# A change to a kernel

A Trainium2 kernel in Tile for eight cores. Each change is traced through the code before it is run; then its result is given, and at the end why.

## The inputs

From the reference program:

~~~python
kernel_name = 'mk_vit_tower_d1_tok_img1024_r4_df9e49'
~~~

The reference program's inputs, by name, type and shape, before any split over the cores:

~~~text
x: bfloat16 [64, 3, 224, 224]
L0_tok_W: bfloat16 [256, 768]
L0_tok_b: bfloat16 [256]
L0_attn_log_A: bfloat16 [256]
L0_attn_W_B: bfloat16 [256, 256]
L0_attn_b_B: bfloat16 [256]
L0_attn_W_C: bfloat16 [256, 256]
L0_attn_b_C: bfloat16 [256]
L0_attn_W_D: bfloat16 [256, 256]
L0_attn_b_D: bfloat16 [256]
L0_attn_log_dt: bfloat16 [1]
L0_ffn_in_proj_w: bfloat16 [768, 256]
L0_ffn_in_proj_b: bfloat16 [768]
L0_ffn_out_proj_w: bfloat16 [256, 256]
L0_ffn_out_proj_b: bfloat16 [256]
L0_ffn_ln1_g: bfloat16 [256]
L0_ffn_ln1_b: bfloat16 [256]
L0_ffn_ln2_g: bfloat16 [256]
L0_ffn_ln2_b: bfloat16 [256]
L0_ffn_wg: bfloat16 [256, 8]
L0_ffn_w1: bfloat16 [8, 256, 1024]
L0_ffn_b1: bfloat16 [8, 1024]
L0_ffn_w2: bfloat16 [8, 1024, 256]
L0_ffn_b2: bfloat16 [8, 256]
~~~

## The kernel

This version passes the check below.

~~~python
import numpy as np
import concourse.bass as bass
import concourse.tile as tile
from concourse import mybir
from concourse.libnrt import ArmIdentity, PhysicalAddress, get_dma_mask_from_physical
from concourse.kernels.custom_comms.mesh import (
    tile_mesh_allgather_device,
    tile_mesh_alltoall_device,
)
F32, F16, BF = mybir.dt.float32, mybir.dt.float16, mybir.dt.bfloat16
AF, ALU, AX = mybir.ActivationFunctionType, mybir.AluOpType, mybir.AxisListType
G8 = [list(range(8))]
CAP, NT, NC, NP, NQ = 1568, 196, 26, 13, 208
EPS = 1e-5
GROUPS = [(0, 2), (2, 5), (5, 9), (9, 13)]
FIN = [(0, 2), (2, 5), (5, 9), (9, 11), (11, 13)]
def input_shard_spec():
    ax = ("core_a", "core_b", "hbm")
    return {
        "x": (ax, None, None, None),
        "L0_ffn_w1": (ax, None, None),
        "L0_ffn_b1": (ax, None),
        "L0_ffn_w2": (ax, None, None),
        "L0_ffn_b2": (ax, None),
    }
def _consts():
    k = np.arange(128)[:, None]
    m = np.arange(128)[None, :]
    ident = k == m
    row = (k % 64) == (m % 64)
    first = row & (k < 64) & (m >= 64)
    tri = (k < 64) & (k < m % 64)
    dup = (k < 64) & (k == m % 64)
    blk = (k // 64) == (m // 64)
    e01 = (k < 2) & (m >= 0)
    f16 = np.concatenate([ident, row, first, tri, dup, blk, e01, e01, e01, e01], 1).astype(np.float16)
    tab = np.zeros((8, 32), np.float32)
    for c in range(8):
        tab[c, 0:13] = [1.0 if 26 * c + 2 * t < NT else 0.0 for t in range(13)]
        tab[c, 16:24] = [1.0 if cc < c else 0.0 for cc in range(8)]
    return f16, tab
def kernel(tc, ins, outs):
    nc = tc.nc
    V, S, P, T, Q = nc.vector, nc.scalar, nc.gpsimd, nc.tensor, nc.sync
    ins = {k: v[:] for k, v in ins.items()}
    out = outs[0][:]
    big_np, tab_np = _consts()
    big_d = nc.inline_tensor(big_np, name="cst_big")
    tab_d = nc.inline_tensor(tab_np, name="cst_tab")
    hsnd = nc.dram_tensor("hsnd", [8, 8, NC, 256], BF)
    hrcv = nc.dram_tensor("hrcv", [8, 8, NC, 256], BF)
    gdr = nc.dram_tensor("gdr", [4, 32, 128], F16)
    pid = nc.sync.partition_id()
    with tc.sbuf_pool(name="const", bufs=1) as cp:
        A = tc.tile_pool(name="pa", bufs=1)
        ap_ = A.__enter__()
        big = cp.tile([128, 1280], F16, name="big")
        Q.dma_start(out=big[:, 0:128], in_=big_d[:, 0:128])
        x = ins["x"]
        xt = [ap_.tile([126, 3584], BF, name=f"X{t}") for t in range(3)]
        def load_x(t):
            n = 3 if t < 2 else 2
            xsrc = x[3 * t:3 * t + n].rearrange("i c (gh pr) w -> (i c gh) (pr w)", pr=16)
            for h in range(2):
                Q.dma_start(out=xt[t][0:n * 42, h * 1792:(h + 1) * 1792], in_=xsrc[:, h * 1792:(h + 1) * 1792])
        def load_rows(name, key, rows, pool=cp):
            t = pool.tile([128, rows // 128, ins[key].shape[-1]], BF, name=name)
            Q.dma_start(out=t[:], in_=ins[key].rearrange("(h p) k -> p h k", p=128))
            return t
        br = cp.tile([128, 4, 256], BF, name="br")
        P.memset(br[:], 0.0)
        def brow(slot, r, key):
            Q.dma_start(out=br[r:r + 1, slot, :], in_=ins[key].unsqueeze(0))
        def col(name, key, n):
            t = cp.tile([128, n // 128], BF, name=name)
            src = ins[key]
            src = src if src.ndim == 1 else src[0]
            Q.dma_start(out=t[:], in_=src.rearrange("(h p) -> p h", p=128))
            return t
        def bcast(name, key, n):
            t = cp.tile([128, n], BF, name=name)
            Q.dma_start(out=t[:], in_=ins[key].unsqueeze(0).partition_broadcast(128))
            return t
        Wsb = load_rows("Wsb", "L0_tok_W", 256, ap_)
        load_x(0)
        brow(0, 0, "L0_tok_b")
        Q.dma_start(out=big[:, 128:1280], in_=big_d[:, 128:1280])
        load_x(1)
        WB = load_rows("WB", "L0_attn_W_B", 256, ap_)
        WD = load_rows("WD", "L0_attn_W_D", 256, ap_)
        WC = load_rows("WC", "L0_attn_W_C", 256, ap_)
        brow(1, 0, "L0_attn_b_B")
        brow(2, 0, "L0_attn_b_C")
        brow(2, 1, "L0_attn_b_D")
        ldt = bcast("ldt", "L0_attn_log_dt", 1)
        lAc = col("lAc", "L0_attn_log_A", 256)
        load_x(2)
        WI = load_rows("WI", "L0_ffn_in_proj_w", 768, ap_)
        WO = load_rows("WO", "L0_ffn_out_proj_w", 256, ap_)
        WG = load_rows("WG", "L0_ffn_wg", 256)
        w1 = ap_.tile([128, 2, 1024], BF, name="w1")
        Q.dma_start(out=w1[:], in_=ins["L0_ffn_w1"][0].rearrange("(h p) k -> p h k", p=128))
        w2 = ap_.tile([128, 8, 256], BF, name="w2")
        Q.dma_start(out=w2[:], in_=ins["L0_ffn_w2"][0].rearrange("(h p) k -> p h k", p=128))
        inb = col("inb", "L0_ffn_in_proj_b", 768)
        g1c = col("g1c", "L0_ffn_ln1_g", 256)
        b1nc = col("b1nc", "L0_ffn_ln1_b", 256)
        brow(3, 0, "L0_ffn_out_proj_b")
        eb1 = col("eb1", "L0_ffn_b1", 1024)
        eb2 = col("eb2", "L0_ffn_b2", 256)
        g1b = bcast("g1b", "L0_ffn_ln1_g", 256)
        b1b = bcast("b1b", "L0_ffn_ln1_b", 256)
        g2b = bcast("g2b", "L0_ffn_ln2_g", 256)
        b2b = bcast("b2b", "L0_ffn_ln2_b", 256)
        tab = cp.tile([128, 32], F32, name="tab")
        Q.dma_start(out=tab[:], in_=tab_d[bass.ds(pid, 1), :].partition_broadcast(128))
        ident = big[:, 0:128]
        mrow = big[:, 128:256]
        mfirst = big[:, 256:384]
        mtri = big[:, 384:512]
        mdup = big[:, 512:640]
        e01 = big[:, 768:1280]
        identb = cp.tile([128, 128], BF, name="identb")
        V.tensor_copy(out=identb[:], in_=ident)
        nidentb = cp.tile([128, 128], BF, name="nidentb")
        V.tensor_scalar(nidentb[:], ident, -1.0, None, op0=ALU.mult)
        mh = cp.tile([128, 4], F32, name="mh")
        V.memset(mh[:], -0.5)
        def ln_scalars(pool, mv, n, w, tag, std=None):
            r = pool.tile([128, 3, 4], F32, tag=tag, name=tag)
            V.tensor_scalar(r[:n, 2, 0:w], mv[:, :, 1], EPS, None, op0=ALU.add)
            P.tensor_tensor(out=r[:n, 0, 0:w], in0=r[:n, 2, 0:w], in1=mh[:n, 0:w], op=ALU.pow)
            V.scalar_tensor_tensor(r[:n, 1, 0:w], mv[:, :, 0], -1.0, r[:n, 0, 0:w], op0=ALU.mult, op1=ALU.mult)
            if std is not None:
                V.tensor_tensor(out=std, in0=r[:n, 2, 0:w], in1=r[:n, 0, 0:w], op=ALU.mult)
            return r
        Vb = cp.tile([128, NC, 2, 128], F16, name="Vb")
        P.memset(Vb[:], 0.0)
        oh = cp.tile([128, 16, 8], F16, name="oh")
        pref = cp.tile([128, 8], F32, name="pref")
        for e in range(8):
            P.memset(pref[:, e:e + 1], float(8 - e))
        gmp = []
        for g in range(4):
            gt = cp.tile([128, 16, 8], F16, name=f"gmp{g}")
            P.memset(gt[:], 0.0)
            gmp.append(gt)
        zr = cp.tile([128, 64, 2, NC], F16, name="zr")
        hh = cp.tile([128, NP, 256], BF, name="hh")
        W12 = cp.tile([128, 8, 514], F16, name="W12")
        WIT = cp.tile([128, 2, 768], BF, name="WIT")
        WOT = cp.tile([128, 2, 256], BF, name="WOT")
        wgs = cp.tile([128, 2, 8], F16, name="wgs")
        wgb = cp.tile([128, 8], F32, name="wgb")
        B12 = cp.tile([128, 4, 256], F16, name="B12")
        OBR = cp.tile([128, 256], F16, name="OBR")
        QT = cp.tile([128, 2, NP * 128], F16, name="QT")
        KT = cp.tile([128, 2, NP * 128], F16, name="KT")
        inb32 = cp.tile([128, 6], F32, name="inb32")
        g1c32 = cp.tile([128, 2], F32, name="g1c32")
        with tc.psum_pool(name="psa", bufs=3) as ps, tc.tile_pool(name="wk", bufs=3) as wp:
            def tp(dt=BF):
                return ps.tile([128, 1024], dt, tag="tp", name="tp")
            def mm():
                return ps.tile([128, 512], F32, tag="mm", name="mm", bufs=5)
            WT = ap_.tile([128, 3, 2, 256], BF, name="WT")
            XT = ap_.tile([128, 2, 4768], BF, name="XT")
            V.memset(XT[:, :, 4704:4768], 0.0)
            for q, js in ((0, (0, 1)), (1, (2,))):
                t = tp()
                for a, j in enumerate(js):
                    for h in range(2):
                        for e in range(2):
                            o = ((a * 2 + h) * 2 + e) * 128
                            T.transpose(t[:, o:o + 128], Wsb[:, e, j * 256 + h * 128:j * 256 + h * 128 + 128], identb[:])
                S.copy(out=WT[:, js[0]:js[-1] + 1].rearrange("p j h e -> p (j h e)"), in_=t[:, 0:len(js) * 512])
            XR = []
            for t in range(3):
                n = 126 if t < 2 else 84
                xr = ap_.tile([126, 2, 14, 128], BF, name=f"XR{t}")
                for h in range(2):
                    V.tensor_copy(out=xr[:n, h].rearrange("p g (r c) -> p g r c", r=8),
                                  in_=xt[t][:n, h * 1792:(h + 1) * 1792].rearrange("p (r g c) -> p g r c", r=8, g=14))
                XR.append(xr)
            def patches(t, h):
                n = 126 if t < 2 else 84
                for b in range(2):
                    pt = tp()
                    for w in range(7):
                        T.transpose(pt[:, w * n:(w + 1) * n], XR[t][:n, h, b * 7 + w, :], identb[:n, :n])
                    dst = XT[:, h, t * 1764:t * 1764 + n * 14].rearrange("p (a g) -> p a g", g=14)[:, :, b * 7:b * 7 + 7]
                    (V.tensor_copy if b and t == 0 else S.copy)(out=dst, in_=pt[:, 0:7 * n].rearrange("p (g a) -> p a g", g=7))
            def transposed(dst, src, ro, scale=None):
                for k in range(2):
                    pt = tp()
                    for r in range(ro):
                        T.transpose(pt[:, r * 128:(r + 1) * 128], src[:, r, k * 128:(k + 1) * 128], identb[:])
                    if scale is not None:
                        V.tensor_scalar(dst[:, k, :], pt[:, :ro * 128], scale, None, op0=ALU.mult)
                    else:
                        S.copy(out=dst[:, k, :], in_=pt[:, :ro * 128])
            WBT = ap_.tile([128, 2, 256], BF, name="WBT")
            WDT = ap_.tile([128, 2, 256], BF, name="WDT")
            WCT = ap_.tile([128, 2, 256], F16, name="WCT")
            coef = ap_.tile([128, 2, 2 * NQ], F32, name="coef")
            dt = cp.tile([128, 1], F32, name="dt")
            Ab = cp.tile([128, 2], F32, name="Ab")
            def ssm_weights():
                S.activation(out=dt[:], in_=ldt[:], func=AF.Exp)
                S.activation(out=Ab[:], in_=lAc[:], func=AF.Exp)
                V.tensor_scalar(Ab[:], Ab[:], dt[:], None, op0=ALU.mult)
                S.activation(out=Ab[:], in_=Ab[:], func=AF.Exp, scale=-1.0)
                P.memset(coef[:], 0.0)
                for h in range(2):
                    for i in range(2):
                        c = coef[:, h, i * NQ + 1:(i + 1) * NQ]
                        V.tensor_scalar(c, c, Ab[:, h:h + 1], None, op0=ALU.add)
                transposed(WBT, WB, 2)
                transposed(WDT, WD, 2)
                transposed(WCT, WC, 2, dt[:])
            u = ap_.tile([104, 8, 2, 256], F16, name="u")
            st1 = ap_.tile([104, 8, 2, 2], F32, name="st1")
            std1 = ap_.tile([104, 8, 2], F32, name="std1")
            dstd = ap_.tile([104, 8, 2, 104], F16, name="dstd")
            uT = ap_.tile([128, 2, 8, NQ], F16, name="uT")
            xs = ap_.tile([128, 2, 8, NQ], F16, name="xs")
            zsend = ap_.tile([128, 8, 8, 2, NC], F16, name="zsend")
            hs = ap_.tile([104, 8, 2, 256], BF, name="hs")
            def stats(dst_mv, src, n):
                b6 = wp.tile([128, 6], F32, tag="b6", name="b6", bufs=4)
                V.bn_stats(out=b6[:n, :], in_=src)
                V.bn_aggr(out=dst_mv, in_=b6[:n, :])
            def embed_a(img):
                m = mm()
                for hf in range(2):
                    o = m[:104, hf * 256:(hf + 1) * 256]
                    T.matmul(o, lhsT=e01[:, 0:104], rhs=br[:, 0, :], start=True, stop=False)
                    for k in range(6):
                        j, h = k % 3, k // 3
                        c0 = img * 588 + hf * 312 + j
                        T.matmul(o, lhsT=XT[:, h, c0:c0 + 310:3], rhs=WT[:, j, h, :], start=False, stop=(k == 5))
                for hf in range(2):
                    o = m[:104, hf * 256:(hf + 1) * 256]
                    stats(st1[:, img, hf, :], o, 104)
                r = ln_scalars(wp, st1[:, img], 104, 2, "ra", std1[:, img, :])
                for hf in range(2):
                    S.activation(out=u[:, img, hf, :], in_=m[:104, hf * 256:(hf + 1) * 256], func=AF.Identity, scale=r[:104, 0, hf:hf + 1], bias=r[:104, 1, hf:hf + 1])
                for hf in range(2):
                    P.tensor_scalar(dstd[:, img, hf, :], ident[:104, :104], std1[:, img, hf:hf + 1], None, op0=ALU.mult)
            def embed_b(img):
                t = tp(F16)
                for k in range(2):
                    for hf in range(2):
                        T.transpose(t[:, k * NQ + hf * 104:k * NQ + hf * 104 + 104], u[:, img, hf, k * 128:(k + 1) * 128], ident[:104, :104])
                V.tensor_copy(out=uT[:, :, img, :], in_=t[:, 0:2 * NQ].rearrange("p (k n) -> p k n", k=2))
            def scan(b):
                for h in range(2):
                    m = mm()
                    T.matmul(m[:, 0:2 * NQ], lhsT=br[:, 1, h * 128:(h + 1) * 128], rhs=e01[:, 0:2 * NQ], start=True, stop=False)
                    for k in range(2):
                        T.matmul(m[:, 0:2 * NQ], lhsT=WBT[:, k, h * 128:(h + 1) * 128], rhs=uT[:, k, 2 * b:2 * b + 2, :].rearrange("p a n -> p (a n)"), start=False, stop=(k == 1))
                    V.tensor_tensor_scan(out=xs[:, h, 2 * b:2 * b + 2, :].rearrange("p a n -> p (a n)"), data0=coef[:, h, :], data1=m[:, 0:2 * NQ], initial=0.0, op0=ALU.mult, op1=ALU.add)
            ZS = {}
            def out_a(img):
                m = mm()
                mv = wp.tile([104, 2, 2], F32, tag="mv", name="mv")
                for hf in range(2):
                    o = m[:104, hf * 256:(hf + 1) * 256]
                    n0 = hf * 104
                    T.matmul(o, lhsT=e01[:, 0:104], rhs=br[:, 2, :], start=True, stop=False)
                    T.matmul(o, lhsT=dstd[:, img, hf, :], rhs=u[:, img, hf, :], start=False, stop=False)
                    for k in range(2):
                        T.matmul(o, lhsT=uT[:, k, img, n0:n0 + 104], rhs=WDT[:, k, :], start=False, stop=False)
                    for k in range(2):
                        T.matmul(o, lhsT=xs[:, k, img, n0:n0 + 104], rhs=WCT[:, k, :], start=False, stop=(k == 1))
                for hf in range(2):
                    stats(mv[:, hf, :], m[:104, hf * 256:(hf + 1) * 256], 104)
                r = ln_scalars(wp, mv[:], 104, 2, "ra")
                zs = wp.tile([104, 2, 256], F16, tag="zs", name="zs")
                for hf in range(2):
                    S.activation(out=zs[:, hf, :], in_=m[:104, hf * 256:(hf + 1) * 256], func=AF.Identity, scale=r[:104, 0, hf:hf + 1], bias=r[:104, 1, hf:hf + 1])
                for hf in range(2):
                    S.activation(out=hs[:, img, hf, :], in_=m[:104, hf * 256:(hf + 1) * 256], func=AF.Identity, bias=st1[:, img, hf, 0:1])
                    Q.dma_start(out=hsnd[4 * hf:4 * hf + 4, img], in_=hs[:, img, hf, :])
                ZS[img] = zs
            def out_b(img):
                zs = ZS[img]
                tt = tp(F16)
                for k in range(2):
                    for hf in range(2):
                        T.transpose(tt[:, k * NQ + hf * 104:k * NQ + hf * 104 + 104], zs[:, hf, k * 128:(k + 1) * 128], ident[:104, :104])
                V.tensor_copy(out=zsend[:, :, img].rearrange("p c k n -> p k c n"), in_=tt[:, 0:2 * NQ].rearrange("p (k c n) -> p k c n", k=2, c=8))
            w12m = ap_.tile([128, 514], F16, name="w12m")
            w1T = ap_.tile([128, 8, 256], BF, name="w1T")
            def merged_a():
                for q in range(2):
                    t = tp()
                    for k in range(2):
                        for f in range(4):
                            T.transpose(t[:, f * 256 + k * 128:f * 256 + k * 128 + 128], w1[:, k, (q * 4 + f) * 128:(q * 4 + f + 1) * 128], identb[:])
                    S.copy(out=w1T[:, q * 4:q * 4 + 4, :].rearrange("p f d -> p (f d)"), in_=t[:])
            def merged_b():
                for k in range(2):
                    m = mm()
                    for f in range(8):
                        T.matmul(m[:, 0:256], lhsT=w1T[:, f, k * 128:(k + 1) * 128], rhs=w2[:, f, :], start=(f == 0), stop=(f == 7))
                    V.tensor_scalar(w12m[:, k * 256:(k + 1) * 256], m[:, 0:256], g1c32[:, k:k + 1], None, op0=ALU.mult)
                hb = mm()
                for f in range(8):
                    for k in range(2):
                        T.matmul(hb[:, f:f + 1], lhsT=w1[:, k, f * 128:(f + 1) * 128], rhs=b1nc[:, k:k + 1], start=(k == 0), stop=(k == 1))
                hbT = ap_.tile([128, 8], BF, name="hbT")
                V.tensor_tensor(out=hbT[:], in0=hb[:, 0:8], in1=eb1[:], op=ALU.add)
                for d in range(2):
                    for f in range(8):
                        T.matmul(hb[:, 16 + d:17 + d], lhsT=w2[:, f, d * 128:(d + 1) * 128], rhs=hbT[:, f:f + 1], start=(f == 0), stop=(f == 7))
                V.tensor_tensor(out=w12m[:, 512:514], in0=hb[:, 16:18], in1=eb2[:], op=ALU.add)
            def attention_weights():
                V.tensor_copy(out=inb32[:], in_=inb[:])
                V.tensor_copy(out=g1c32[:], in_=g1c[:])
                m = mm()
                T.matmul(m[:, 0:256], lhsT=e01[:, 0:128], rhs=br[:, 3, :], start=True, stop=False)
                for k in range(2):
                    T.matmul(m[:, 0:256], lhsT=inb[:, 4 + k:5 + k].to_broadcast([128, 128]), rhs=WOT[:, k, :], start=False, stop=(k == 1))
                S.copy(out=OBR[:], in_=m[:, 0:256])
                for k in range(2):
                    V.tensor_scalar(wgs[:, k, :], WG[:, k, :], g1c32[:, k:k + 1], None, op0=ALU.mult)
                m = mm()
                for k in range(2):
                    T.matmul(m[:, 0:8], lhsT=b1nc[:, k:k + 1].to_broadcast([128, 128]), rhs=WG[:, k, :], start=(k == 0), stop=(k == 1))
                V.tensor_copy(out=wgb[:], in_=m[:, 0:8])
            with tc.manual_schedule(engines={mybir.EngineType.PE}):
                patches(0, 0)
                patches(0, 1)
                for n in range(8):
                    embed_a(n)
                    if n == 0:
                        ssm_weights()
                    if n < 2:
                        patches(1, n)
                    elif 3 <= n < 5:
                        patches(2, n - 3)
                    if n >= 1:
                        embed_b(n - 1)
                    if n >= 5:
                        out_b(n - 5)
                    if n >= 3:
                        out_a(n - 3)
                    if n == 5:
                        transposed(WOT, WO, 2)
                    if n >= 2 and n % 2 == 0:
                        scan(n // 2 - 1)
                out_a(5)
                embed_b(7)
                out_b(3)
                scan(3)
                transposed(WIT, WI, 6)
                out_b(4)
                attention_weights()
                out_a(6)
                out_a(7)
                out_b(5)
                merged_a()
                out_b(6)
                out_b(7)
                merged_b()
            tile_mesh_alltoall_device(tc, zr[:].rearrange("p (r l) k n -> p r (l k n)", r=8), zsend[:].rearrange("p c l k n -> p c (l k n)"), replica_groups=G8)
            tile_mesh_allgather_device(tc, W12[:], w12m[:], "R p f -> S p R f", replica_groups=G8)
            hin, hout = hsnd[:].rearrange("s l n d -> s (l n d)"), hrcv[:].rearrange("s l n d -> s (l n d)")
            tile_mesh_alltoall_device(tc, hout, hin, "R S F -> S R F", replica_groups=G8)
            for n2 in range(2):
                Q.dma_start(out=hh[n2 * 64:n2 * 64 + 64], in_=hrcv[:].rearrange("r l (t two) d -> two (r l) t d", two=2)[n2])
        A.__exit__(None, None, None)
        with tc.tile_pool(name="pc", bufs=1) as cc, tc.tile_pool(name="wc", bufs=2) as wc, tc.psum_pool(name="psc", bufs=2) as ps:
            def tp16():
                return ps.tile([128, 1024], F16, tag="tp", name="tp16")
            def mm():
                return ps.tile([128, 512], F32, tag="mm", name="mm", bufs=4)
            z1T = cc.tile([128, NP, 2, 128], F16, name="z1T")
            y1 = cc.tile([128, NP, 256], F16, name="y1")
            moe = cc.tile([128, NP, 256], F16, name="moe")
            b12t = cc.tile([128, 2, 4, 128], F16, name="b12t")
            P.memset(b12t[:], 0.0)
            def expert_bias():
                for d in range(2):
                    for t in range(4):
                        P.tensor_copy(out=b12t[:, d, t, t * 8:t * 8 + 8], in_=W12[:, :, 512 + d])
                bt = tp16()
                for t in range(4):
                    for d in range(2):
                        T.transpose(bt[:, t * 256 + d * 128:t * 256 + d * 128 + 128], b12t[:, d, t, :], ident)
                S.copy(out=B12[:].rearrange("p t d -> p (t d)"), in_=bt[:])
            def inputs(g):
                a, b = GROUPS[g]
                np_ = b - a
                W = np_ * 128
                cols = slice(a * 128, b * 128)
                zv = zr[:].rearrange("p l k n -> p k n l")
                for dst, f0, eng in ((QT, 0, 0), (KT, 2, 1)):
                    for f in range(2):
                        m = mm()
                        for k in range(2):
                            T.matmul(m[:, 0:W], lhsT=WIT[:, k, (f0 + f) * 128:(f0 + f + 1) * 128], rhs=zv[:, k, 2 * a:2 * b], start=(k == 0), stop=(k == 1))
                        if eng == 0 or f == 1:
                            S.activation(out=dst[:, f, cols], in_=m[:, 0:W], func=AF.Identity, bias=inb32[:, f0 + f:f0 + f + 1])
                        else:
                            V.tensor_scalar(dst[:, f, cols], m[:, 0:W], inb32[:, f0 + f:f0 + f + 1], None, op0=ALU.add)
                for n0 in range(2 * a, 2 * b, 4):
                    nn = min(4, 2 * b - n0)
                    m = mm()
                    for n in range(nn):
                        for h2 in range(2):
                            for k in range(2):
                                T.matmul(m[h2 * 64:h2 * 64 + 64, n * 128:(n + 1) * 128], lhsT=zr[:, :, k, n0 + n],
                                         rhs=WIT[:, k, 512:768].rearrange("p (a h d) -> p h a d", a=2, h=2)[:, h2], start=(k == 0), stop=(k == 1))
                    for h2 in range(2):
                        pr = slice(h2 * 64, h2 * 64 + 64)
                        (S.copy if h2 else V.tensor_copy)(out=Vb[pr, n0:n0 + nn, :, h2 * 64:h2 * 64 + 64], in_=m[pr, 0:nn * 128].rearrange("p (n a d) -> p n a d", n=nn, a=2))
            def scores(g):
                a, b = GROUPS[g]
                np_ = b - a
                W = np_ * 128
                sc = ps.tile([128, 2, 512], F32, tag="sc", name="sc", bufs=1)
                for t in range(np_):
                    for n2 in range(2):
                        c0 = (a + t) * 128 + n2 * 64
                        for hp in range(2):
                            for h2 in range(2):
                                pr = slice(h2 * 64, h2 * 64 + 64)
                                T.matmul(sc[n2 * 64:n2 * 64 + 64, h2, (t * 2 + hp) * 64:(t * 2 + hp) * 64 + 64], lhsT=QT[pr, hp, c0:c0 + 64], rhs=KT[pr, hp, c0:c0 + 64], start=True, stop=True)
                mx = wc.tile([128, 2, 8], F32, tag="mx", name="mx")
                sv = sc[:, :, 0:W].rearrange("p h (a m) -> p h a m", m=64)
                V.tensor_reduce(out=mx[:, :, 0:2 * np_], in_=sv, axis=AX.X, op=ALU.max)
                sub = wc.tile([128, 2, 512], F32, tag="sub", name="sub", bufs=1)
                V.tensor_tensor(out=sub[:, :, 0:W].rearrange("p h (a m) -> p h a m", m=64), in0=sv, in1=mx[:, :, 0:2 * np_].unsqueeze(3).to_broadcast([128, 2, 2 * np_, 64]), op=ALU.subtract)
                ex = wc.tile([128, 8, 2, 64], F16, tag="ex", name="ex")
                S.activation(out=ex[:, 0:2 * np_].rearrange("p a h m -> p h a m"), in_=sub[:, :, 0:W].rearrange("p h (a m) -> p h a m", m=64), func=AF.Exp, scale=0.125)
                sm = wc.tile([128, 8, 2], F32, tag="sm", name="sm")
                V.tensor_reduce(out=sm[:, 0:2 * np_], in_=ex[:, 0:2 * np_], axis=AX.X, op=ALU.add)
                V.reciprocal(out=sm[:, 0:2 * np_], in_=sm[:, 0:2 * np_])
                P.tensor_tensor(out=ex[:, 0:2 * np_], in0=ex[:, 0:2 * np_], in1=sm[:, 0:2 * np_].unsqueeze(3).to_broadcast([128, 2 * np_, 2, 64]), op=ALU.mult)
                return ex
            def values(g, ex):
                a, b = GROUPS[g]
                np_ = b - a
                W = np_ * 128
                pt = tp16()
                for q in range(2 * np_):
                    T.transpose(pt[:, q * 128:q * 128 + 128], ex[:, q].rearrange("p h m -> p (h m)"), ident)
                PT = wc.tile([128, 4, 2, 128], F16, tag="PT", name="PT")
                V.tensor_copy(out=PT[:, 0:np_].rearrange("p t a l -> p (t a l)"), in_=pt[:, 0:np_ * 256])
                OT = wc.tile([128, 2, 512], F16, tag="OT", name="OT")
                for hp in range(2):
                    ot = mm()
                    for t in range(np_):
                        for n2 in range(2):
                            T.matmul(ot[:, t * 128 + n2 * 64:t * 128 + n2 * 64 + 64], lhsT=Vb[:, 2 * (a + t) + n2, hp, :], rhs=PT[:, t, hp, n2 * 64:n2 * 64 + 64], start=True, stop=True)
                    S.copy(out=OT[:, hp, 0:W], in_=ot[:, 0:W])
                return OT
            def project_a(g, OT):
                a, b = GROUPS[g]
                np_ = b - a
                zs1 = []
                for t0 in range(0, np_, 2):
                    tn = min(2, np_ - t0)
                    ao = mm()
                    mv = wc.tile([128, 2, 2], F32, tag="mv", name="mvc")
                    for t in range(t0, t0 + tn):
                        o = ao[:, (t - t0) * 256:(t - t0) * 256 + 256]
                        T.matmul(o, lhsT=ident, rhs=OBR[:], start=True, stop=False)
                        for n2 in range(2):
                            for k in range(2):
                                T.matmul(o[n2 * 64:n2 * 64 + 64, k * 128:(k + 1) * 128], lhsT=zr[:, :, k, 2 * (a + t) + n2], rhs=ident, start=False, stop=False)
                        for k in range(2):
                            T.matmul(o, lhsT=OT[:, k, t * 128:(t + 1) * 128], rhs=WOT[:, k, :], start=False, stop=(k == 1))
                    for t in range(t0, t0 + tn):
                        b6 = wc.tile([128, 6], F32, tag="b6", name="b6c", bufs=4)
                        V.bn_stats(out=b6[:], in_=ao[:, (t - t0) * 256:(t - t0) * 256 + 256])
                        V.bn_aggr(out=mv[:, t - t0, :], in_=b6[:])
                    r = ln_scalars(wc, mv[:, 0:tn], 128, tn, "rc")
                    for t in range(t0, t0 + tn):
                        z1 = wc.tile([128, 256], F16, tag="z1", name="z1", bufs=8)
                        S.activation(out=z1[:], in_=ao[:, (t - t0) * 256:(t - t0) * 256 + 256], func=AF.Identity, scale=r[:, 0, t - t0:t - t0 + 1], bias=r[:, 1, t - t0:t - t0 + 1])
                        zs1.append(z1)
                return zs1
            def project_b(g, zs1):
                a, b = GROUPS[g]
                np_ = b - a
                for t0 in range(0, np_, 2):
                    tn = min(2, np_ - t0)
                    pz = tp16()
                    for t in range(t0, t0 + tn):
                        for k in range(2):
                            T.transpose(pz[:, (t - t0) * 256 + k * 128:(t - t0) * 256 + k * 128 + 128], zs1[t][:, k * 128:(k + 1) * 128], ident)
                    V.tensor_copy(out=z1T[:, a + t0:a + t0 + tn].rearrange("p t k n -> p (t k n)"), in_=pz[:, 0:tn * 256])
            def residual(g, zs1):
                a, b = GROUPS[g]
                for t in range(b - a):
                    P.tensor_tensor(out=y1[:, a + t, :], in0=zs1[t][:], in1=g1b[:], op=ALU.mult)
                    P.tensor_tensor(out=y1[:, a + t, :], in0=y1[:, a + t, :], in1=b1b[:], op=ALU.add)
            def gating(g):
                a, b = GROUPS[g]
                np_ = b - a
                m = mm()
                for t in range(np_):
                    for k in range(2):
                        T.matmul(m[:, t * 8:t * 8 + 8], lhsT=z1T[:, a + t, k, :], rhs=wgs[:, k, :], start=(k == 0), stop=(k == 1))
                lgs = wc.tile([128, 4, 8], F32, tag="lgs", name="lgs")[:, 0:np_]
                V.tensor_tensor(out=lgs, in0=m[:, 0:np_ * 8].rearrange("p (t e) -> p t e", e=8), in1=wgb[:].unsqueeze(1).to_broadcast([128, np_, 8]), op=ALU.add)
                gm = wc.tile([128, 4], F32, tag="gm", name="gm")[:, 0:np_]
                gmb = gm.unsqueeze(2).to_broadcast([128, np_, 8])
                V.tensor_reduce(out=gm, in_=lgs, axis=AX.X, op=ALU.max)
                V.tensor_tensor(out=lgs, in0=lgs, in1=gmb, op=ALU.subtract)
                eq = wc.tile([128, 4, 8], F32, tag="eq", name="eq")[:, 0:np_]
                V.scalar_tensor_tensor(eq, lgs, 0.0, pref[:].unsqueeze(1).to_broadcast([128, np_, 8]), op0=ALU.is_ge, op1=ALU.mult)
                S.activation(out=lgs, in_=lgs, func=AF.Exp)
                gate = wc.tile([128, 4], F32, tag="gate", name="gate")[:, 0:np_]
                V.tensor_reduce(out=gate, in_=lgs, axis=AX.X, op=ALU.add)
                V.reciprocal(out=gate, in_=gate)
                V.tensor_reduce(out=gm, in_=eq, axis=AX.X, op=ALU.max)
                V.tensor_tensor(out=eq, in0=eq, in1=gmb, op=ALU.is_equal)
                V.tensor_tensor(out=oh[:, a:b, :], in0=eq, in1=tab[:, a:b].unsqueeze(2).to_broadcast([128, np_, 8]), op=ALU.mult)
                V.tensor_tensor(out=gmp[g][:, 0:np_, :], in0=oh[:, a:b, :], in1=gate.unsqueeze(2).to_broadcast([128, np_, 8]), op=ALU.mult)
            def spread(g):
                np_ = GROUPS[g][1] - GROUPS[g][0]
                gt = tp16()
                T.transpose(gt[:, 0:128], gmp[g][:].rearrange("p t e -> p (t e)"), ident)
                gT = wc.tile([128, 128], F16, tag="gT", name="gT")
                V.tensor_copy(out=gT[:], in_=gt[:, 0:128])
                Q.dma_start(out=gdr[g, 0:np_ * 8], in_=gT[0:np_ * 8, :])
                gb = wc.tile([128, 4, 8, 128], F16, tag="gb", name="gb")
                Q.dma_start(out=gb[:, 0:np_].rearrange("p t e n -> p (t e n)"), in_=gdr[g:g + 1, 0:np_ * 8].rearrange("o a n -> o (a n)").partition_broadcast(128))
                return gT, gb
            def experts(g, t):
                gT, gb = G[g]
                a, b = GROUPS[g]
                xg = wc.tile([128, 8, 2, 128], F16, tag="xg", name="xg", bufs=3)
                V.tensor_tensor(out=xg[:].rearrange("p e k n -> p k e n"), in0=z1T[:, a + t].unsqueeze(2).to_broadcast([128, 2, 8, 128]),
                                  in1=gb[:, t].unsqueeze(1).to_broadcast([128, 2, 8, 128]), op=ALU.mult)
                m = mm()
                o = m[:, 0:256]
                T.matmul(o, lhsT=gT[:], rhs=B12[:, t, :], start=True, stop=False)
                for e in range(8):
                    for k in range(2):
                        T.matmul(o, lhsT=xg[:, e, k, :], rhs=W12[:, e, k * 256:(k + 1) * 256], start=False, stop=(e == 7 and k == 1))
                if KP:
                    S.activation(out=moe[:, a + t, :], in_=o, func=AF.Identity, scale=KP[0][:, a + t:a + t + 1])
                else:
                    S.copy(out=moe[:, a + t, :], in_=o)
                    late.append(a + t)
            call = cc.tile([128, 8, 8], F16, name="call")
            def counts():
                m = mm()
                for t in range(NP):
                    T.matmul(m[:, 0:8], lhsT=mrow, rhs=oh[:, t, :], start=(t == 0), stop=(t == NP - 1))
                cnt = cc.tile([128, 8], F16, name="cnt")
                V.tensor_copy(out=cnt[:], in_=m[:, 0:8])
                tile_mesh_allgather_device(tc, call[:], cnt[:], "R p f -> S p R f", replica_groups=G8)
            def keeps():
                loc = mm()
                lv = loc[:, 0:104].rearrange("p (t e) -> p t e", e=8)
                T.matmul(loc[:, 0:104], lhsT=mfirst, rhs=oh[:, 0:NP].rearrange("p t e -> p (t e)"), start=True, stop=False)
                for t in range(NP - 1):
                    T.matmul(lv[:, t + 1:, :], lhsT=mrow, rhs=oh[:, t:t + 1, :].to_broadcast([128, NP - 1 - t, 8]), start=False, stop=False)
                ccm = cc.tile([128, 8, 8], F16, name="ccm")
                V.tensor_tensor(out=ccm[:], in0=call[:], in1=tab[:, 16:24].unsqueeze(2).to_broadcast([128, 8, 8]), op=ALU.mult)
                for c in range(8):
                    T.matmul(lv, lhsT=mtri, rhs=call[:, c:c + 1, :].to_broadcast([128, NP, 8]), start=False, stop=False)
                for c in range(8):
                    T.matmul(lv, lhsT=mdup, rhs=ccm[:, c:c + 1, :].to_broadcast([128, NP, 8]), start=False, stop=(c == 7))
                kq = cc.tile([128, NP, 8], F32, name="kq")
                V.scalar_tensor_tensor(kq[:], lv, float(CAP), oh[:, 0:NP], op0=ALU.is_lt, op1=ALU.mult)
                kp = cc.tile([128, NP], F32, name="kp")
                V.tensor_reduce(out=kp[:], in_=kq[:], axis=AX.X, op=ALU.add)
                return kp
            every = cc.tile([128, 8, NP, 256], BF, name="every")
            ob = cc.tile([128, NP, 256], BF, name="ob")
            epst = cc.tile([128, 1], F32, name="epst")
            V.memset(epst[:], EPS)
            phys_of = {}
            for k in range(512):
                arm = ArmIdentity(k, n=512)
                phys_of[arm.node_id_4, arm.logical] = k % 128
            ov = out.rearrange("l (m two) d -> two l m d", two=2)
            def clear(g):
                a, b = GROUPS[g]
                for c in range(0, 8, 2):
                    P.memset(every[:, c:c + 2, a:b, :].bitcast(F32), 0.0)
            def skip(g):
                a, b = GROUPS[g]
                P.tensor_tensor(out=hh[:, a:b, :], in0=hh[:, a:b, :], in1=b2b[:].unsqueeze(1).to_broadcast([128, b - a, 256]), op=ALU.add)
            def final_a(a, b):
                kp = KP[0]
                np_ = b - a
                mv = wc.tile([128, 4, 2], F32, tag="mvd", name="mvd")
                v = wc.tile([128, 4, 256], F16, tag="v", name="v")
                for t in range(a, b):
                    if t in late:
                        S.activation(out=moe[:, t, :], in_=moe[:, t, :], func=AF.Identity, scale=kp[:, t:t + 1])
                    V.tensor_tensor(out=v[:, t - a, :], in0=moe[:, t, :], in1=y1[:, t, :], op=ALU.add)
                    b6 = wc.tile([128, 6], F32, tag="b6", name="b6d", bufs=4)
                    V.bn_stats(out=b6[:], in_=v[:, t - a, :])
                    V.bn_aggr(out=mv[:, t - a, :], in_=b6[:])
                r = wc.tile([128, 2, 4], F32, tag="rd", name="rd")
                S.activation(out=r[:, 0, 0:np_], in_=mv[:, 0:np_, 1], func=AF.Sqrt, bias=epst[:])
                V.reciprocal(out=r[:, 0, 0:np_], in_=r[:, 0, 0:np_])
                V.scalar_tensor_tensor(r[:, 1, 0:np_], mv[:, 0:np_, 0], -1.0, r[:, 0, 0:np_], op0=ALU.mult, op1=ALU.mult)
                return a, b, v, r
            def final_b(a, b, v, r):
                np_ = b - a
                y = wc.tile([128, 4, 256], BF, tag="y", name="y")
                for t in range(np_):
                    S.activation(out=y[:, t, :], in_=v[:, t, :], func=AF.Identity, scale=r[:, 0, t:t + 1], bias=r[:, 1, t:t + 1])
                V.tensor_tensor(out=y[:, 0:np_], in0=y[:, 0:np_], in1=g2b[:].unsqueeze(1).to_broadcast([128, np_, 256]), op=ALU.mult)
                V.tensor_tensor(out=ob[:, a:b, :], in0=y[:, 0:np_], in1=hh[:, a:b, :], op=ALU.add)
            def send(gather, q, a, b):
                for arm in tc.SwitchCoreId([mybir.EngineType.Pool]):
                    rank = arm.logical % 8
                    dst = phys_of[arm.node_id_4, arm.logical - rank]
                    pa = PhysicalAddress.from_phys(dst, node_id=arm.node_id_4)
                    mask = get_dma_mask_from_physical(int(arm) % 128, dst)
                    gather.remote_dma(every[:, rank, a:b, :], ob[:, a:b, :], remote_sem=gather.sems[q], pid=pa.pnc, routing_id=pa.rid, dma_engine_mask=mask)
                    if rank == 0:
                        total = 0
                        for r in range(8):
                            total += get_dma_mask_from_physical(phys_of[arm.node_id_4, arm.logical + r], dst).bit_count()
                        gather.wait_inc(gather.sems[q], total, acquire=[every[:, :, a:b, :]])
            def store(a, b):
                for t in range(a, b):
                    C = 8 if t < 7 else 7
                    for n2 in range(2):
                        Q.dma_start(out=ov[n2, :, t:t + 13 * C - 12:13], in_=every[n2 * 64:n2 * 64 + 64, 0:C, t, :])
            EX, O, Z, G, KP, late = {}, {}, {}, {}, [], []
            with tc.manual_schedule(engines={mybir.EngineType.PE, mybir.EngineType.Pool}):
                inputs(0)
                EX[0] = scores(0)
                inputs(1)
                EX[1] = scores(1)
                O[0] = values(0, EX[0])
                Z[0] = project_a(0, O[0])
                inputs(2)
                EX[2] = scores(2)
                project_b(0, Z[0])
                O[1] = values(1, EX[1])
                gating(0)
                expert_bias()
                Z[1] = project_a(1, O[1])
                residual(0, Z[0])
                inputs(3)
                G[0] = spread(0)
                project_b(1, Z[1])
                clear(0)
                EX[3] = scores(3)
                gating(1)
                O[2] = values(2, EX[2])
                Z[2] = project_a(2, O[2])
                clear(1)
                G[1] = spread(1)
                residual(1, Z[1])
                project_b(2, Z[2])
                O[3] = values(3, EX[3])
                gating(2)
                Z[3] = project_a(3, O[3])
                G[2] = spread(2)
                residual(2, Z[2])
                clear(2)
                experts(0, 0)
                experts(0, 1)
                project_b(3, Z[3])
                gating(3)
                counts()
                G[3] = spread(3)
                residual(3, Z[3])
                experts(1, 0)
                experts(1, 1)
                KP.append(keeps())
                experts(1, 2)
                skip(0)
                skip(1)
                skip(2)
                skip(3)
                clear(3)
                with tc.collective(replica_groups=G8, shared_outs=[every[:]], sems=5) as gather:
                    F0 = final_a(*FIN[0])
                    F1 = final_a(*FIN[1])
                    experts(2, 0)
                    final_b(*F0)
                    send(gather, 0, *FIN[0])
                    store(*FIN[0])
                    experts(2, 1)
                    final_b(*F1)
                    send(gather, 1, *FIN[1])
                    store(*FIN[1])
                    experts(2, 2)
                    experts(2, 3)
                    F2 = final_a(*FIN[2])
                    experts(3, 0)
                    final_b(*F2)
                    experts(3, 1)
                    F3 = final_a(*FIN[3])
                    send(gather, 2, *FIN[2])
                    store(*FIN[2])
                    experts(3, 2)
                    final_b(*F3)
                    experts(3, 3)
                    F4 = final_a(*FIN[4])
                    send(gather, 3, *FIN[3])
                    store(*FIN[3])
                    final_b(*F4)
                    send(gather, 4, *FIN[4])
                    store(*FIN[4])
~~~

## The check

Each version is built for the chip and then run in the instruction-level simulator with its race detector on. The run must end, and the outputs must be finite and agree with the reference within bounds. A version can fail by a data race, a semaphore race, a deadlock, NaN or inf, wrong values, a read of memory that it has not written, or a refusal by the build. The simulator fills memory that was never written with NaN and refuses most reads of bytes that still belong to an earlier tile. Tile gives a tile its slot at its first write; tiles of one tag take their slots in the order in which the code first writes them, while other ready work may be reordered; a deadlock over slots is found when the kernel is built. The race detector takes semaphore waits and drains, with what follows from them, as order. Queue order serves between TensorE's matmuls and transposes, except in the row-tile case below; on another engine it does not order a compute instruction's write after an earlier compute instruction's read, whatever the distance. It also counts as data races, when nothing orders them, two engines on one PSUM bank and 32-partition quadrant, reads included; two matmuls from different row tiles of one tiling mode into one bank and quadrant; and two Pool instructions in which different Q7 cores both read or both write the same 16 partitions, the cores being counted from each operand's start partition. A wait on an engine's compute instruction covers its earlier compute instructions. Most reads of SBUF or PSUM bytes last written under another tensor's name are refused, padding included.

## Change 1, to the kernel above

~~~diff
--- before.py
+++ after.py
@@ -290,7 +290,7 @@
                     for hf in range(2):
                         T.transpose(tt[:, k * NQ + hf * 104:k * NQ + hf * 104 + 104], zs[:, hf, k * 128:(k + 1) * 128], ident[:104, :104])
                 V.tensor_copy(out=zsend[:, :, img].rearrange("p c k n -> p k c n"), in_=tt[:, 0:2 * NQ].rearrange("p (k c n) -> p k c n", k=2, c=8))
-            w12m = ap_.tile([128, 514], F16, name="w12m")
+            w12m = cp.tile([128, 514], F16, name="w12m")
             w1T = ap_.tile([128, 8, 256], BF, name="w1T")
             def merged_a():
                 for q in range(2):
@@ -401,10 +401,7 @@
                         m = mm()
                         for k in range(2):
                             T.matmul(m[:, 0:W], lhsT=WIT[:, k, (f0 + f) * 128:(f0 + f + 1) * 128], rhs=zv[:, k, 2 * a:2 * b], start=(k == 0), stop=(k == 1))
-                        if eng == 0 or f == 1:
-                            S.activation(out=dst[:, f, cols], in_=m[:, 0:W], func=AF.Identity, bias=inb32[:, f0 + f:f0 + f + 1])
-                        else:
-                            V.tensor_scalar(dst[:, f, cols], m[:, 0:W], inb32[:, f0 + f:f0 + f + 1], None, op0=ALU.add)
+                        S.activation(out=dst[:, f, cols], in_=m[:, 0:W], func=AF.Identity, bias=inb32[:, f0 + f:f0 + f + 1])
                 for n0 in range(2 * a, 2 * b, 4):
                     nn = min(4, 2 * b - n0)
                     m = mm()
@@ -437,8 +434,9 @@
                 S.activation(out=ex[:, 0:2 * np_].rearrange("p a h m -> p h a m"), in_=sub[:, :, 0:W].rearrange("p h (a m) -> p h a m", m=64), func=AF.Exp, scale=0.125)
                 sm = wc.tile([128, 8, 2], F32, tag="sm", name="sm")
                 V.tensor_reduce(out=sm[:, 0:2 * np_], in_=ex[:, 0:2 * np_], axis=AX.X, op=ALU.add)
-                V.reciprocal(out=sm[:, 0:2 * np_], in_=sm[:, 0:2 * np_])
-                P.tensor_tensor(out=ex[:, 0:2 * np_], in0=ex[:, 0:2 * np_], in1=sm[:, 0:2 * np_].unsqueeze(3).to_broadcast([128, 2 * np_, 2, 64]), op=ALU.mult)
+                rs = wc.tile([128, 8, 2], F16, tag="rs", name="rs")
+                V.reciprocal(out=rs[:, 0:2 * np_], in_=sm[:, 0:2 * np_])
+                V.tensor_tensor(out=ex[:, 0:2 * np_], in0=ex[:, 0:2 * np_], in1=rs[:, 0:2 * np_].unsqueeze(3).to_broadcast([128, 2 * np_, 2, 64]), op=ALU.mult)
                 return ex
             def values(g, ex):
                 a, b = GROUPS[g]
~~~

### Trace

1. The hunks in order.
 - `w12m` moves from pool `ap_` ("pa", closed by `A.__exit__`) to `cp` ("const"), [128, 514] F16, 1028 bytes per partition.
 - `inputs`: the K projection's f=0 evacuation moves from VectorE to ScalarE; PSUM tag "mm", destination `KT`.
 - `scores`: new tile `rs` [128, 8, 2] F16 in `wc` (bufs=2); the reciprocal writes `rs` instead of `sm`; the multiply on `ex` moves from Pool to VectorE and reads `rs`.

2. `w12m` space. Const gains 1028 bytes, padded at most to 1152. In the first phase pa loses the same amount, so that total is unchanged. In the second phase const stays while pa is gone, so the pc/wc phase grows by about 1.1 KiB, plus `rs` (32 bytes, padded at most to 128, times 2 slots). Is the second phase near the limit?
 - Const, in bytes: big 2560, br 2048, Vb 26·2·128·2 = 13312, zr 64·2·26·2 = 6656, hh 13·256·2 = 6656, W12 8·514·2 = 8224, WIT 3072, WOT 1024, B12 2048, OBR 512, QT 6656, KT 6656, WG 32, oh 256, gmp 4·256, the g/b broadcasts 4·512, identb and nidentb 512, w12m 1028, and about 20 small tiles at up to 128 each. About 67 KB.
 - pc: z1T 6656, y1 6656, moe 6656, b12t 2048, every 8·13·256·2 = 53248, ob 6656, small ones about 1.5 KB. About 83 KB.
 - wc, two slots unless stated: sub 4096 (1 slot), ex 2048·2, PT 2048·2, OT 2048·2, z1 512·8, gT 512, gb 8192·2, xg 4096·3, v 2048·2, y 2048·2, small tags about 4 KB. About 62 KB.
 - The sum is about 212,000 bytes; the usable space is about 208 KiB. This is within 5 KiB, so it needs exact addition.

3. Exact second-phase sum, unpadded for the large tiles.
 - Const large: 2560+2048+13312+6656+6656+8224+3072+1024+2048+512+6656+6656 = 59424; identb 256, nidentb 256, broadcasts 2048, gmp 1024, oh 256, w12m 1028: 64292. Small: ldt, lAc, inb, g1c, b1nc, eb1, eb2, tab 128, mh, pref, wgs, wgb, inb32, g1c32, WG, dt, Ab: 17 tiles, at 32 bytes each about 650, at 128 each 2176. Const is 64.9 to 66.5 KB.
 - pc: 6656·4 = 26624 (z1T, y1, moe, ob), +2048+53248 = 81920; call 128, cnt 16, ccm 128, kq 416, kp 52, epst 4: at most 1024. About 82.9 KB.
 - wc: sub 4096, ex 4096, PT 4096, OT 4096, z1 4096, gT 512, gb 16384, xg 12288, v 4096, y 4096 = 57856. Small: mx, sm, rs, mv, rc, lgs, gm, eq, gate, mvd, rd, two slots each, 22·128 = 2816; b6 4·128 = 512. About 61.2 KB.
 - With every small tile at 128: 66468+82944+61184 = 210596, plus padding of W12 (8224 to 8320) and w12m (to 1152), about 210.8 KB, against about 212,800. The corrected total is below the limit by about 2 KB. It fits.

4. Does moving `w12m` affect sharing? Writers are `merged_b`'s two `V.tensor_scalar` and the `V.tensor_tensor` over 512:514, covering all 514 columns; the reader is the allgather. All are under the same name, before `A.__exit__`. The allgather is a DMA out of SBUF, and a const address is never reused. Closed.

5. ScalarE evacuation: `KT[:, 0, cols]`, PSUM [128, W], W at most 512, F32 in, F16 out to SBUF, bias `inb32[:, 2:3]` F32. This is the form already used for f=1. The bank has one writer, PE, and one reader. `inb32` is complete from `attention_weights`. Value unchanged: in + bias. Closed.

6. `rs`: `V.reciprocal(out=rs[:, 0:2 * np_], in_=sm...)`, F32 in, F16 out, in SBUF. Could the builder refuse low precision? That concern belongs to accumulation; the sum itself stays F32 in `sm`, and a reciprocal does not accumulate. Range: the row maximum contributes exp(0)=1 and there are 64 terms, so sm lies in [1, 64] and 1/sm in [1/64, 1], normal in F16 with relative error 2^-11. `ex` is F16 anyway.

7. The multiply: `in0` F16 `ex`, `in1` F16 broadcast with step 0, shape [128, 2np, 2, 64], all at partition 0, so no differing quadrants. In-place output matches in0 element by element. `rs` is written over 0:2np and read over 0:2np: g=0, 4 rows; g=2, 8 rows; g=3, 8 rows. No unwritten bytes.

8. Order. Pool is in `manual_schedule`, VectorE is not; Tile adds the waits: reciprocal to multiply on `rs`, S.activation to multiply on `ex`, multiply to PE transposes in `values`. Removing a Pool instruction removes a wait with it, and no hand-written semaphore counts it. Do slots cycle? `rs` has two slots, released by the multiply in the same call; `ex` g=2 waits for `values(0)`, issued earlier on PE. No cycle.

9. Nothing found fails. The riskiest new access is the second-phase space, closed by the sum in step 3; next is the F16 `rs`, closed by the range 1/64 to 1. The forecast is a pass.

Verdict before the run: it passes the check (chance of passing: 87 in 100).

### Result

The version was refused by the build.

~~~text
ValueError: Not accumulating in float32! This might be a precision bug. Fix or silence `with nc.allow_low_precision(reason=...):`
~~~

## Trying a fix

The message is a build-time precision refusal that names no instruction. The first result type that the change narrows is in `V.reciprocal(out=rs[:, 0:2 * np_], in_=sm[:, 0:2 * np_])`: `sm` is F32, `rs` is F16. Every other reciprocal printed writes F32, and so did this one. The sum before it still writes F32, and F16 outputs of `tensor_tensor` pass elsewhere, so the reciprocal is likely the refused call. Step 6 raised the check but limited it to accumulations; range and relative error do not decide it. A repair must compute the reciprocal in F32 and still give the VectorE multiply its F16 operand. Restoring the in-place reciprocal on `sm` and rounding by `V.tensor_copy` does both; making `rs` F32 would drop the narrow operand. No other printed reciprocal or reduction writes F16.

~~~diff
--- before.py
+++ after.py
@@ -436,5 +436,6 @@
                 V.tensor_reduce(out=sm[:, 0:2 * np_], in_=ex[:, 0:2 * np_], axis=AX.X, op=ALU.add)
                 rs = wc.tile([128, 8, 2], F16, tag="rs", name="rs")
-                V.reciprocal(out=rs[:, 0:2 * np_], in_=sm[:, 0:2 * np_])
+                V.reciprocal(out=sm[:, 0:2 * np_], in_=sm[:, 0:2 * np_])
+                V.tensor_copy(out=rs[:, 0:2 * np_], in_=sm[:, 0:2 * np_])
                 V.tensor_tensor(out=ex[:, 0:2 * np_], in0=ex[:, 0:2 * np_], in1=rs[:, 0:2 * np_].unsqueeze(3).to_broadcast([128, 2 * np_, 2, 64]), op=ALU.mult)
                 return ex
~~~

The reciprocal again has the F32 form of the passing kernel, and the copy is a plain rounding of values between 1/64 and 1. No tile is added beyond `rs`; step 3's second-phase sum leaves about 2 KB. Tile orders reciprocal, copy and multiply. The refusal may have hidden a later fault: a space shortage after moving `w12m`, or a routing choice shifted by F16 rounding. Both look unlikely, so a pass is expected. Chance of passing: 87 in 100.

The patched version passed the check.

The run bears out the reciprocal as the refused call: the same tiles and the same VectorE multiply pass once it writes F32. It leaves open how far the builder's precision check reaches. The patched version was not run on a chip. The patch only quiets the check: the multiply still reads the reciprocal rounded to F16, and the rounding merely moves from the output of `V.reciprocal` to the copy. It keeps the change whole, at the price of one added `V.tensor_copy` per group. The statement before the run that a repair must compute the reciprocal in F32 is too strong: the message itself offers `with nc.allow_low_precision(reason=...):` as another way. No other printed place needs mending.

## Why change 1 failed

The builder's float32 check covers a `V.reciprocal` whose output is float16, although a reciprocal sums nothing. The rule comes from the message, read together with the run: only the reciprocal's destination changed and a rounding copy followed it. Before the change the reciprocal wrote back into the F32 tile `sm`, which kept the check quiet. The F16 copy and the multiply into F16 `ex` pass.

Step 6's range holds by the code, so the F16 values are sound. Only the builder's precision check objects.

On a chip. The build refuses this version, so no program exists and nothing reaches a chip.

The trace in hindsight. Step 6 went wrong. It raised the right question, "Could the builder refuse low precision?", and closed it with "a reciprocal does not accumulate". That is true of the arithmetic but assumes that the builder classifies instructions the same way; no printed line supports that.

The printed code offered a hint: the reciprocals on `sm`, `gate` and `r[:, 0, 0:np_]` all write F32 tiles in the passing kernel, so the changed call had no precedent. That does not prove a refusal, but it left the question open, and the check counts any refusal by the build as a failure. Step 9 then repeated the closure as a range argument, which speaks to values and not to the builder.

Step 3 also has a slip: its total is meant to round small tiles to 128 bytes, but it gives the small pc tiles "at most 1024", while at that rounding the six take 1152, since `kq` (416 bytes) takes 512. The total still stays about 2 KB below the limit. The patched version, with the same tiles, passed, so space was not the fault.

To carry over. When a change gives a VectorE reciprocal a float16 output, expect the builder's float32 check to cover it even though it sums nothing; look for a float32 destination with a rounding copy after it, since a range argument about the values does not answer that check.
